# A change to a kernel

A Trainium2 kernel in raw Bass. Each change is traced through the code before it is run; then its result is given, and at the end why.

## The inputs

The reference program's inputs, by name, type and shape:

~~~text
x: float32 [128, 512]
src: int32 [4096]
dst: int32 [4096]
edge_attr_4: float32 [4096, 4]
edge_attr_8: float32 [4096, 8]
L0_gnn_ln1_w: float32 [512]
L0_gnn_ln1_b: float32 [512]
L0_gnn_w_in: float32 [1536, 512]
L0_gnn_b_in: float32 [1536]
L0_gnn_w_out: float32 [512, 512]
L0_gnn_b_out: float32 [512]
L0_gnn_ln2_w: float32 [512]
L0_gnn_ln2_b: float32 [512]
L0_gnn_w1: float32 [2048, 512]
L0_gnn_b1: float32 [2048]
L0_gnn_w2: float32 [512, 2048]
L0_gnn_b2: float32 [512]
L1_gnn_W_up0: float32 [128, 128]
L1_gnn_W_up1: float32 [128, 128]
L1_gnn_W_mlp1: float32 [8, 64]
L1_gnn_W_mlp2: float32 [64, 64]
L1_gnn_W_mlp3: float32 [64, 64]
L1_gnn_W_mlp4: float32 [64, 512]
L1_gnn_W_out0: float32 [256, 128]
L1_gnn_W_out1: float32 [256, 128]
L2_gnn_W1: float32 [512, 1024]
L2_gnn_b1: float32 [1024]
L2_gnn_W2: float32 [1024, 512]
L2_gnn_b2: float32 [512]
L2_gnn_eps: float32 [1]
L3_gnn_W1: float32 [512, 64]
L3_gnn_b1: float32 [64]
L3_gnn_W2: float32 [64, 512]
L3_gnn_b2: float32 [512]
~~~

## The kernel

This version passes the check below. Parts that the changes do not touch are left out, as marked.

~~~python
import concourse.bass as bass
from concourse import mybir
from contextlib import ExitStack
N = 128
D = 512
DB = D // 128
E = 4096
EC = E // 128
SB = 4
SBC = EC // SB
HALF = 512
H = 8
DH = D // H
F0 = 4 * D
F0B = F0 // 128
F2 = 2 * D
F2B = F2 // 128
F3 = 64
MUL = 128
RB = 8
HID = 64
EPS = 1e-5
NEG = -1e9
SILU_2MOM = 1.679177
AVG_NEIGH = 10.0
T_SOFT, T_NORM2, T_H1 = 12, 22, 29
POOL_OH = 10
WARM = 11
UNROLL = 4
C_BQK, C_BV, C_LN1W, C_LN1B, C_LN2W, C_LN2B = 0, 8, 12, 16, 20, 24
C_B1, C_L2B1, C_EPS, C_Y = 28, 44, 52, 53
C_ALL = C_Y + 4 * EC
def gnn_stack(nc, x_d, cols_d, idx_d, srow_d, feat_d, wm1_d, wm23_d, w4_d, brow_d, b31_d,
              wqk_d, wv_d, wout_d, w1_d, w2_d, wup_d, wo_d, l2w1_d, l2w2_d, l3w1_d, l3w2_d, out_d):
    f32, bf16, f32r, i32 = mybir.dt.float32, mybir.dt.bfloat16, mybir.dt.float32r, mybir.dt.int32
    ALU, ACT, AX = mybir.AluOpType, mybir.ActivationFunctionType, mybir.AxisListType
    ctx = ExitStack()
    with ctx:
        base = (nc.sbuf_base + 63) // 64 * 64
        size = {f32: 4, f32r: 4, i32: 4, bf16: 2}
        def at(name, offset, shape, dt):
            return nc.alloc_sbuf_tensor_at(name, shape, dt, offset=offset)
        cursor = [base]
        def sb(name, shape, dt):
            n = size[dt]
            for s in shape[1:]:
                n *= s
            t = at(name, cursor[0], shape, dt)
            cursor[0] += (n + 63) // 64 * 64
            return t
# ... lines 51 to 53 left out
        o_wv = cursor[0]
        wv = sb("wv", [128, DB, D], f32)
        wout = sb("wout", [128, DB, D], f32)
        l2w2 = at("l2w2", o_wv, [128, F2B, D], f32)
        o_w1 = cursor[0]
        w1 = sb("w1", [128, 4, DB, 512], f32)
        o_w2 = cursor[0]
        w2 = sb("w2", [128, F0B, D], f32)
        wup = sb("wup", [128, 2, MUL], f32)
        wo = sb("wo", [128, 4, MUL], f32)
        wm1 = sb("wm1", [2 * RB, 128], f32)
        wm23 = sb("wm23", [128, 2, 128], f32)
        w4 = sb("w4", [128, 4 * MUL], f32)
        w4hi = sb("w4hi", [128, 4 * MUL], f32r)
        w4lo = sb("w4lo", [128, 4 * MUL], f32r)
        l3w1 = sb("l3w1", [128, DB, F3], f32)
        l3w2 = sb("l3w2", [F3 + 1, D], f32)
        o_tpw = cursor[0]
        tpw = sb("tpw", [128, EC, 4 * MUL], f32)
        chunk_bytes = 4 * MUL * 4
        stk = [at(f"stk{s}", o_tpw + (26 + 2 * s) * chunk_bytes, [128, 2, HALF], f32r) for s in range(3)]
        stk.append(sb("stk3", [128, 2, HALF], f32r))
        qkT = at("qkT", o_tpw + 20 * chunk_bytes, [128, 8, 128], f32)
        prob = at("prob", o_tpw + 22 * chunk_bytes, [128, H, 128], f32)
        probT = at("probT", o_tpw + 24 * chunk_bytes, [128, H, 128], f32)
        hid0T = at("hid0T", o_wqk, [128, F0B, 128], f32)
        feat = at("feat", o_w1, [2 * RB, SB, HALF], f32)
        hid = [at(f"hid{i}", o_w1 + (i + 1) * 4 * SB * HALF, [128, SB, HALF], f32) for i in range(2)]
        ohs = at("ohs", o_w2, [128, EC, 128], bf16)
        ohd = at("ohd", o_w2 + EC * 256, [128, EC, 128], bf16)
        o = o_w1
        gsel = [at(f"gsel{i}", o + i * 512, [128, 128], f32r) for i in range(UNROLL)]
        o += UNROLL * 512
        oh = [at(f"oh{i}", o + i * 512, [128, 128], f32) for i in range(UNROLL)]
        o += UNROLL * 512
        ysel = [at(f"ysel{i}", o + i * 2048, [128, 4, 128], f32) for i in range(UNROLL)]
        o += UNROLL * 2048
        tdot = [at(f"tdot{i}", o + i * 512, [128, 128], f32) for i in range(2)]
        o += 1024
        src_i = at("src_i", o, [128, E], i32)
        assert o + 4 * E <= o_w2
        xup_hi = at("xup_hi", o_w2, [128, D], f32r)
        xup_lo = at("xup_lo", o_w2 + 2048, [128, D], f32r)
        msg = at("msg", o_w2 + 4096, [128, 8, 128], f32)
        msgT = at("msgT", o_w2 + 8192, [128, 8, 128], f32)
        hid2T = at("hid2T", o_w2 + 12288, [128, F2B, 128], f32)
        prod = [at(f"prod{i}", o_w2 + 16384 + i * 3072, [128, 6, 128], f32) for i in range(UNROLL)]
        assert 16384 + UNROLL * 3072 <= 4 * F0B * D
        warm = sb("warm", [128, D], bf16)
        cols = sb("cols", [128, C_ALL], f32)
        idx_i = sb("idx_i", [128, 2, EC], i32)
        end_f = sb("end_f", [128, 2, EC], f32)
# ... lines 106 to 108 left out
        iota_row = sb("iota_row", [128, 128], f32)
        iota_rb = sb("iota_rb", [128, 128], bf16)
        iota_p = sb("iota_p", [128, 1], f32)
# ... lines 112 to 122 left out
        xr = sb("xr", [128, D], f32)
        un = sb("un", [128, D], f32)
        hT = sb("hT", [128, DB, 128], f32)
        stats = sb("stats", [128, 6], f32)
        mv = sb("mv", [128, 2], f32)
        ve = sb("ve", [128, 1], f32)
        rstd = sb("rstd", [128, 1], f32)
# ... lines 130 to 137 left out
        P = [ctx.enter_context(nc.psum_tensor(f"bank{i}", [128, 512], f32)) for i in range(8)]
        def sem(name):
            return ctx.enter_context(nc.semaphore(name))
        in_x, in_cols, in_idx, in_srow, in_feat, in_wm = (sem(f"in_{n}") for n in ("x", "cols", "idx", "srow", "feat", "wm"))
        in_w4, in_brow, in_wqk, in_wv, in_wout = (sem(f"in_{n}") for n in ("w4", "brow", "wqk", "wv", "wout"))
# ... lines 143 to 146 left out
        consts_ready, iota_cast, zeroed, idx_cast = (
            sem(n) for n in ("consts_ready", "iota_cast", "zeroed", "idx_cast"))
# ... lines 149 to 151 left out
        rad_mm, rad_act, split_ready, w4_split = sem("rad_mm"), sem("rad_act"), sem("split_ready"), sem("w4_split")
        hi_ready, tpw_mm, tpw_act, tpw_dve = sem("hi_ready"), sem("tpw_mm"), sem("tpw_act"), sem("tpw_dve")
# ... lines 154 to 158 left out
        o_mm, o_ready, proj_mm, hb_ready, xr_ready = (
            sem("o_mm"), sem("o_ready"), sem("proj_mm"), sem("hb_ready"), sem("xr_ready"))
        up_mm, up_act, up_dve, down_mm, res_ready = sem("up_mm"), sem("up_act"), sem("up_dve"), sem("down_mm"), sem("res_ready")
        lift_mm, lift_hi, lift_ready = sem("lift_mm"), sem("lift_hi"), sem("lift_ready")
        gsel_ready, oh_ready, ysel_ready = sem("gsel_ready"), sem("oh_ready"), sem("ysel_ready")
        gathered, t_steps, prod_ready, scattered = sem("gathered"), sem("t_steps"), sem("prod_ready"), sem("scattered")
        msg_dve, msg_act, msgT_mm, msgT_dve, msgT_act = (
            sem("msg_dve"), sem("msg_act"), sem("msgT_mm"), sem("msgT_dve"), sem("msgT_act"))
        l1_mm, l1_done = sem("l1_mm"), sem("l1_done")
# ... lines 168 to 171 left out
        by_dve = (4, 5, 7, 8)
        def taken(c):
            n = sum(1 for k in by_dve if k <= c)
            return (tpw_dve, n) if c in by_dve else (tpw_act, c + 1 - n)
        def y_of(c, m):
            return cols[:, bass.ds(C_Y + 4 * c + m, 1)]
        block = ctx.enter_context(nc.Block())
        @block.sync
        def _(sp):
            sp.dma_start(xs[:, :], x_d).then_inc(in_x, 16)
            sp.dma_start(idx_i[:, :, :], idx_d).then_inc(in_idx, 16)
            sp.dma_start(cols[:, :], cols_d).then_inc(in_cols, 16)
            sp.dma_start(w4[:, :], w4_d).then_inc(in_w4, 16)
            sp.dma_start(wqk[:, :, :], wqk_d).then_inc(in_wqk, 16)
            sp.dma_start(wv[:, :, :], wv_d).then_inc(in_wv, 16)
            sp.dma_start(brow[:, :, :], brow_d.partition_broadcast(128)).then_inc(in_brow, 16)
            sp.dma_start(wout[:, :, :], wout_d).then_inc(in_wout, 16)
            sp.dma_start(wup[:, :, :], wup_d).then_inc(in_small, 16)
            sp.dma_start(wo[:, :, :], wo_d).then_inc(in_small, 16)
            sp.dma_start(l3w1[:, :, :], l3w1_d).then_inc(in_small, 16)
            sp.dma_start(l3w2[:, :], l3w2_d).then_inc(in_small, 16)
            sp.dma_start(b31[:, :], b31_d.partition_broadcast(128)).then_inc(in_small, 16)
            sp.wait_ge(rad_mm, 12)
            sp.wait_ge(split_ready, 2 * SB)
            for j in range(4):
                sp.dma_start(w1[:, j, :, :], w1_d[:, j, :, :]).then_inc(in_w1[j], 16)
            sp.wait_ge(counts_mm, 2)
            for j in range(4):
                sp.dma_start(w2[:, 4 * j:4 * j + 4, :], w2_d[:, 4 * j:4 * j + 4, :]).then_inc(in_w2[j], 16)
            sp.wait_ge(up_mm, F0B)
            sp.dma_start(src_i[:, :], srow_d.partition_broadcast(128)).then_inc(in_srow, 16)
            sp.wait_ge(down_mm, 1)
            sp.dma_start(l2w1[:, :, :], l2w1_d).then_inc(in_l2w1, 16)
            sp.wait_ge(proj_mm, 1)
            sp.dma_start(l2w2[:, :, :], l2w2_d).then_inc(in_l2w2, 16)
            for g in range(2):
                half = slice(g * 256, g * 256 + 256)
                sp.wait_ge(out_ready, g + 1)
                sp.dma_start(out_d[:, half], un[:, half]).then_inc(out_sent, 16)
            sp.wait_ge(out_sent, 32)
        @block.gpsimd
        def _(pool):
            pool.memset(neghalf[:, :], -0.5).then_inc(consts_ready, 1)
            pool.iota(iota_row[:, :], pattern=[[1, 128]], base=0, channel_multiplier=0,
                      allow_small_or_imprecise_dtypes=True).then_inc(consts_ready, 1)
            pool.iota(iota_p[:, :], pattern=[[1, 1]], base=0, channel_multiplier=1,
                      allow_small_or_imprecise_dtypes=True).then_inc(consts_ready, 1)
            pool.memset(ident[:, :], 0.0).then_inc(zeroed, 1)
            pool.wait_ge(zeroed, 1)
            pool.affine_select(out=ident[:, :], in_=ident[:, :], compare_op=ALU.not_equal, fill=1.0,
                               base=0, pattern=[[-1, 128]], channel_multiplier=1).then_inc(consts_ready, 1)
            def root(n):
                pool.wait_ge(var_ready, n)
                pool.tensor_tensor(rstd[:, :], ve[:, :], neghalf[:, :], ALU.pow).then_inc(rstd_ready, 1)
            pool.wait_ge(consts_ready, 4)
            root(1)
            root(2)
            pool.wait_ge(idx_cast, 1)
            for c in range(EC - POOL_OH, EC):
                pool.tensor_scalar(ohd[:, c, :], iota_row[:, :], end_f[:, 1, c:c + 1], None,
                                   ALU.is_equal).then_inc(onehots_pool, 1)
            pool.wait_ge(h_ready, 1)
            pool.wait_ge(in_brow, 16)
# ... lines 235 to 237 left out
            pool.wait_ge(xr_ready, 1)
            pool.wait_ge(hb_ready, 2)
            pool.tensor_tensor(xs[:, :], xs[:, :], xr[:, :], ALU.add).then_inc(hb_ready, 1)
            root(4)
            pool.wait_ge(up_mm, F0B)
            pool.wait_ge(in_srow, 16)
            pool.wait_ge(idx_cast, 1)
            for c in range(EC):
                b = c % UNROLL
                if c >= UNROLL:
                    pool.wait_ge(gathered, c - UNROLL + 1)
                pool.tensor_scalar(gsel[b][:, :], src_i[:, c * 128:(c + 1) * 128], iota_p[:, :], None,
                                   ALU.is_equal).then_inc(gsel_ready, 1)
                if c >= UNROLL:
                    pool.wait_ge(scattered, c - UNROLL + 1)
                pool.tensor_scalar(oh[b][:, :], iota_row[:, :], end_f[:, 1, c:c + 1], None,
                                   ALU.is_equal).then_inc(oh_ready, 1)
            root(5)
            pool.wait_ge(h_ready, 5)
            pool.tensor_tensor(xs[:, :], xs[:, :], brow[:, 2, :], ALU.add).then_inc(hb2_ready, 1)
            pool.wait_ge(rstd_ready, 5)
            pool.tensor_scalar(un[:, :], hn[:, :], rstd[:, :], None, ALU.mult).then_inc(hb2_ready, 1)
            pool.wait_ge(hb2_ready, 2)
            pool.tensor_tensor(xs[:, :], xs[:, :], un[:, :], ALU.add).then_inc(hb2_ready, 1)
            root(6)
        @block.scalar
        def _(act):
# ... lines 265 to 268 left out
            def radial(layer):
                for s in range(SB):
                    act.wait_ge(rad_mm, SB * layer + s + 1)
                    scale = RB ** -0.5 if layer == 0 else SILU_2MOM * HID ** -0.5
                    act.activation(hid[layer % 2][:, s, :], P[4 + s][:, :], ACT.Silu,
                                   scale=scale).then_inc(rad_act, 1)
            def tpw_out(cs):
                for c in cs:
                    if c not in by_dve:
                        act.wait_ge(tpw_mm, c + 1)
                        act.activation(tpw[:, c, :], P[4 + c % 4][:, :], ACT.Copy,
                                       scale=SILU_2MOM * HID ** -0.5).then_inc(tpw_act, 1)
            def xn_out(w, b):
                for j in (2, 3):
                    act.activation(hT[:, j, :], P[1][:, (j - 2) * 128:(j - 1) * 128], ACT.Identity,
                                   scale=cols[:, w + j:w + j + 1],
                                   bias=cols[:, b + j:b + j + 1]).then_inc(hT_act, 1)
            radial(0)
            act.wait_ge(in_cols, 16)
# ... lines 288 to 292 left out
            for s in range(SB):
                act.activation(stk[s][0:64, 0, :], hid[0][0:64, s, :], ACT.Copy).then_inc(hi_ready, 1)
                act.activation(stk[s][64:128, 1, :], hid[0][64:128, s, :], ACT.Copy).then_inc(hi_ready, 1)
            act.wait_ge(v_mm, 1)
            act.activation(vn[:, :], P[0][:, :], ACT.Copy).then_inc(v_ready, 1)
            act.preload_act_table(ACT.Exp)
            tpw_out(range(0, 3))
# ... lines 300 to 308 left out
            act.wait_ge(probT_mm, 2)
            act.activation(probT[:, 4:8, :], P[1][:, :], ACT.Copy).then_inc(probT_act, 1)
            tpw_out(range(T_SOFT, T_NORM2))
            act.wait_ge(hT_ready, 2)
            xn_out(C_LN2W, C_LN2B)
            for j in range(1, F0B, 2):
                act.wait_ge(up_mm, j + 1)
                act.activation(hid0T[:, j, :], P[j % 3][:, 0:128], ACT.Relu,
                               bias=cols[:, C_B1 + j:C_B1 + j + 1]).then_inc(up_act, 1)
            tpw_out(range(T_NORM2, T_H1))
            act.wait_ge(hT_ready, 3)
            act.activation(hT[:, 2:4, :], P[1][:, 0:256], ACT.Copy).then_inc(hT_act, 1)
            tpw_out(range(T_H1, EC))
            def weigh(c, k, first):
                act.wait_ge(oh_ready, c + 1)
                if not first:
                    act.wait_ge(scattered, c - UNROLL + 1)
                for m in range(4):
                    last = act.activation(ysel[k][:, m, :], oh[k][:, :], ACT.Copy, scale=y_of(c, m))
                last.then_inc(ysel_ready, 1)
            for k in range(UNROLL):
                weigh(k, k, True)
            with act.Fori(1, EC // UNROLL) as i:
                for k in range(UNROLL):
                    weigh(i * UNROLL + k, k, False)
            act.wait_ge(scattered, EC)
            act.activation(msg[:, 4:7, :], P[7][:, 0:384], ACT.Copy).then_inc(msg_act, 1)
            act.activation(msg[:, 7, :], P[7][:, 384:512], ACT.Copy, scale=3.0 ** -0.5).then_inc(msg_act, 1)
            act.wait_ge(msgT_mm, 2)
            act.activation(msgT[:, 4:8, :], P[1][:, :], ACT.Copy).then_inc(msgT_act, 1)
            for j in range(1, F2B, 2):
                act.wait_ge(up2_mm, j + 1)
                act.activation(hid2T[:, j, :], P[(1, 2, 4, 5)[j % 4]][:, 0:128], ACT.Relu,
                               bias=cols[:, C_L2B1 + j:C_L2B1 + j + 1]).then_inc(up2_act, 1)
            act.wait_ge(hT_ready, 4)
            act.activation(hT[:, 2:4, :], P[1][:, 0:256], ACT.Copy).then_inc(hT_act, 1)
        @block.vector
        def _(dve):
            chained = [0]
            def link(ins):
                chained[0] += 1
                ins.then_inc(dve_chain, 1)
                dve.wait_ge(dve_chain, chained[0])
            def stat(src):
                link(dve.bn_stats(stats[:, :], src))
                link(dve.bn_aggr(mv[:, :], stats[:, :]))
                dve.tensor_scalar(ve[:, :], mv[:, 1:2], EPS, None, ALU.add).then_inc(var_ready, 1)
            def relu_norm(n):
                stat(xs[:, :])
                link(dve.tensor_scalar(hn[:, :], xs[:, :], mv[:, 0:1], 0.0, ALU.subtract, ALU.max))
                dve.wait_ge(rstd_ready, n)
                ins = dve.tensor_scalar(hn[:, :], hn[:, :], rstd[:, :], None, ALU.mult)
                ins.then_inc(h_ready, 1)
            def relu_center():
                stat(xs[:, :])
                dve.tensor_scalar(hn[:, :], xs[:, :], mv[:, 0:1], 0.0, ALU.subtract, ALU.max).then_inc(h_ready, 1)
            def affine_norm(src, n):
                stat(src)
                dve.wait_ge(rstd_ready, n)
                dve.tensor_scalar(zn[:, :], src, mv[:, 0:1], rstd[:, :], ALU.subtract, ALU.mult)\
                   .then_inc(h_ready, 1)
            def tpw_out(*cs):
                for c in cs:
                    assert c in by_dve
                    dve.wait_ge(tpw_mm, c + 1)
                    dve.tensor_scalar(tpw[:, c, :], P[4 + c % 4][:, :], SILU_2MOM * HID ** -0.5, None,
                                      ALU.mult).then_inc(tpw_dve, 1)
            dve.memset(warm[:, :], 0.0).then_inc(warm_ready, 1)
            dve.wait_ge(in_x, 16)
            relu_norm(1)
# ... lines 379 to 382 left out
            dve.wait_ge(in_idx, 16)
            dve.tensor_copy(end_f[:, :, :], idx_i[:, :, :]).then_inc(idx_cast, 1)
            dve.wait_ge(idx_cast, 1)
            def onehot(k, t, cs):
                for c in cs:
                    dve.tensor_scalar(t[:, c, :], iota_rb[:, :], end_f[:, k, c:c + 1], None,
                                      ALU.is_equal).then_inc(onehots, 1)
            onehot(0, ohs, range(12))
            dve.wait_ge(in_cols, 16)
            dve.wait_ge(hT_ready, 1)
            for j in (0, 1):
                dve.tensor_scalar(hT[:, j, :], P[0][:, j * 128:(j + 1) * 128],
                                  cols[:, C_LN1W + j:C_LN1W + j + 1], cols[:, C_LN1B + j:C_LN1B + j + 1],
                                  ALU.mult, ALU.add).then_inc(hT_dve, 1)
            dve.wait_ge(in_w4, 16)
            link(dve.tensor_copy(w4hi[:, :], w4[:, :]))
            dve.tensor_tensor(w4lo[:, :], w4[:, :], w4hi[:, :], ALU.subtract).then_inc(w4_split, 1)
            onehot(0, ohs, range(12, EC))
            onehot(1, ohd, range(EC - POOL_OH))
            for s in range(SB):
                h = hid[0][:, s, :]
                dve.wait_ge(hi_ready, 2 * s + 1)
                dve.tensor_tensor(stk[s][64:128, 0, :], h[0:64, :], stk[s][0:64, 0, :],
                                  ALU.subtract).then_inc(split_ready, 1)
                dve.wait_ge(hi_ready, 2 * s + 2)
                dve.tensor_tensor(stk[s][0:64, 1, :], h[64:128, :], stk[s][64:128, 1, :],
                                  ALU.subtract).then_inc(split_ready, 1)
            for g in range(2):
                dve.wait_ge(qk_mm, g + 1)
# ... lines 412 to 416 left out
            link(dve.tensor_tensor(adj[:, :], P[1][:, 0:128], ident[:, :], ALU.add))
            dve.tensor_scalar(eps1[:, :], cols[:, C_EPS:C_EPS + 1], 1.0, None, ALU.add).then_inc(dve_chain, 1)
            link(dve.tensor_scalar(mask[:, :], adj[:, :], 0.5, NEG, ALU.is_lt, ALU.mult))
            chained[0] += 1
            dve.wait_ge(dve_chain, chained[0])
            dve.scalar_tensor_tensor(out=cnt_sd[:, :], in0=ident[:, :], scalar=eps1[:, :], in1=P[1][:, 0:128],
                                     op0=ALU.mult, op1=ALU.add).then_inc(counts_ready, 1)
            dve.tensor_tensor(cnt_ds[:, :], P[1][:, 128:256], ident[:, :], ALU.add).then_inc(counts_ready, 1)
            for g in range(2):
# ... lines 426 to 432 left out
                dve.tensor_scalar(smax[:, 4 * g:4 * g + 4], smax[:, 4 * g:4 * g + 4], -1.0, None,
                                  ALU.mult).then_inc(max_ready, 1)
            tpw_out(4, 5)
            for g in range(2):
                dve.wait_ge(exp_ready, 4 * g + 4)
                link(dve.reciprocal(srec[:, 4 * g:4 * g + 4], ssum[:, 4 * g:4 * g + 4]))
                for b in range(4):
                    s = 4 * g + b
                    dve.tensor_scalar(prob[:, s, :], prob[:, s, :], srec[:, s:s + 1], None,
                                      ALU.mult).then_inc(prob_ready, 1)
                if g == 0:
                    tpw_out(7, 8)
# ... lines 445 to 447 left out
            dve.tensor_tensor(oT[:, :, :], P[2][:, :].rearrange("p (b n) -> p b n", b=4),
                              cols[:, C_BV:C_BV + 4].unsqueeze(2).broadcast_to([128, 4, 128]),
                              ALU.add).then_inc(o_ready, 1)
            dve.wait_ge(proj_mm, 1)
            dve.wait_ge(hb_ready, 1)
            dve.tensor_tensor(xr[:, :], P[3][:, :], un[:, :], ALU.add).then_inc(xr_ready, 1)
# ... lines 454 to 456 left out
            for j in (0, 1):
                dve.tensor_scalar(hT[:, j, :], P[0][:, j * 128:(j + 1) * 128],
                                  cols[:, C_LN2W + j:C_LN2W + j + 1], cols[:, C_LN2B + j:C_LN2B + j + 1],
                                  ALU.mult, ALU.add).then_inc(hT_dve, 1)
            for j in range(0, F0B, 2):
                dve.wait_ge(up_mm, j + 1)
                dve.tensor_scalar(hid0T[:, j, :], P[j % 3][:, 0:128], cols[:, C_B1 + j:C_B1 + j + 1], 0.0,
                                  ALU.add, ALU.max).then_inc(up_dve, 1)
            dve.wait_ge(down_mm, 1)
            dve.wait_ge(hb_ready, 3)
            dve.tensor_tensor(xs[:, :], P[3][:, :], xs[:, :], ALU.add).then_inc(res_ready, 1)
            dve.wait_ge(res_ready, 1)
# ... lines 469 to 475 left out
            dve.scalar_tensor_tensor(out=xup_lo[:, :], in0=P[2][:, :], scalar=nscale[:, :], in1=xup_hi[:, :],
                                     op0=ALU.mult, op1=ALU.subtract).then_inc(lift_ready, 1)
            def messages(c, k, first):
                b = k % 2
                g, p, t = P[k], prod[k], tdot[b]
                w = tpw[:, bass.ds(c, 1), :].rearrange("p a (q u) -> p (a q) u", q=4)
                dve.wait_ge(gathered, c + 1)
                if not first:
                    dve.wait_ge(scattered, c - UNROLL + 1)
                dve.tensor_scalar(t[:, :], g[:, 128:256], y_of(c, 1), None, ALU.mult).then_inc(t_steps, 1)
                dve.tensor_tensor(p[:, 0:5:4, :], g[:, 0:128].unsqueeze(1).broadcast_to([128, 2, 128]),
                                  w[:, 0:2, :], ALU.mult)
                dve.wait_ge(t_steps, 3 * c + 1)
                dve.scalar_tensor_tensor(out=t[:, :], in0=g[:, 256:384], scalar=y_of(c, 2), in1=t[:, :],
                                         op0=ALU.mult, op1=ALU.add).then_inc(t_steps, 1)
                dve.wait_ge(t_steps, 3 * c + 2)
                dve.scalar_tensor_tensor(out=t[:, :], in0=g[:, 384:512], scalar=y_of(c, 3), in1=t[:, :],
                                         op0=ALU.mult, op1=ALU.add).then_inc(t_steps, 1)
                dve.tensor_tensor(p[:, 1:4, :], g[:, 128:512].rearrange("p (m u) -> p m u", m=3),
                                  w[:, 2:3, :].broadcast_to([128, 3, 128]), ALU.mult)
                dve.wait_ge(t_steps, 3 * c + 3)
                dve.tensor_tensor(p[:, 5, :], t[:, :], w[:, 3, :], ALU.mult).then_inc(prod_ready, 1)
            for k in range(UNROLL):
                messages(k, k, True)
            with dve.Fori(1, EC // UNROLL) as i:
                for k in range(UNROLL):
                    messages(i * UNROLL + k, k, False)
            dve.wait_ge(scattered, EC)
            dve.tensor_copy(msg[:, 0:4, :], P[6][:, :].rearrange("p (b n) -> p b n", b=4)).then_inc(msg_dve, 1)
            dve.wait_ge(msgT_mm, 1)
            dve.tensor_copy(msgT[:, 0:4, :], P[0][:, :].rearrange("p (b n) -> p b n", b=4)).then_inc(msgT_dve, 1)
            dve.wait_ge(l1_mm, 1)
            final = (2 * MUL) ** -0.5 / AVG_NEIGH
            dve.scalar_tensor_tensor(out=xs[:, 0:128], in0=P[4][:, 0:128], scalar=final, in1=xs[:, 0:128],
                                     op0=ALU.mult, op1=ALU.add).then_inc(l1_done, 1)
            xv = xs[:, 128:512].rearrange("p (v m) -> p m v", m=3)
            dve.scalar_tensor_tensor(out=xv, in0=P[4][:, 128:512].rearrange("p (m v) -> p m v", m=3),
                                     scalar=final, in1=xv, op0=ALU.mult, op1=ALU.add).then_inc(l1_done, 1)
            dve.wait_ge(l1_done, 2)
            relu_center()
            dve.wait_ge(rstd_ready, 5)
            dve.tensor_scalar(cnt_n[:, :], cnt_sd[:, :], rstd[:, :], None, ALU.mult).then_inc(h_ready, 1)
            dve.wait_ge(rst_mm, 1)
            dve.tensor_copy(hT[:, :, :], P[0][:, :].rearrange("p (b n) -> p b n", b=4)).then_inc(rst_ready, 1)
# ... lines 520 to 533 left out
            link(dve.scalar_tensor_tensor(out=r3[:, 0:F3], in0=P[2][:, 0:F3], scalar=rstd[:, :], in1=b31[:, :],
                                          op0=ALU.mult, op1=ALU.add))
            dve.tensor_scalar(r3[:, 0:F3], r3[:, 0:F3], 0.0, None, ALU.max).then_inc(r3_ready, 1)
            dve.wait_ge(z3_mm, 1)
            dve.tensor_copy(zT[:, :], P[4][0:F3 + 1, 0:128]).then_inc(z3_ready, 1)
# ... lines 539 to 543 left out
        def _(pe):
            def transposes(src, n, dsts, signal):
                for j in range(n):
                    last = pe.transpose(dsts[j], src[j], ident[:, :])
                last.then_inc(signal, 1)
            def radial(layer):
                for s in range(SB):
                    if layer == 0:
                        pe.matmul(P[4 + s][:, :], wm1[:, :], feat[:, s, :], start=True, stop=True).then_inc(rad_mm, 1)
                    else:
                        pe.wait_ge(rad_act, SB * (layer - 1) + s + 1)
                        pe.matmul(P[4 + s][:, :], wm23[:, layer - 1, :], hid[(layer - 1) % 2][:, s, :],
                                  start=True, stop=True).then_inc(rad_mm, 1)
            def paths(cs):
                for c in cs:
                    s, half, col = c // SBC, c % SBC // 4, c % 4 * 128
                    if c >= 4:
                        pe.wait_ge(*taken(c - 4))
                    h = stk[s][:, half, col:col + 128]
                    pe.matmul(P[4 + c % 4][:, :], h, w4hi[:, :], start=True, stop=False)
                    pe.matmul(P[4 + c % 4][:, :], h, w4lo[:, :], start=False, stop=True).then_inc(tpw_mm, 1)
            def blocks(src):
                return [src[:, j * 128:(j + 1) * 128] for j in range(4)]
# ... lines 567 to 635 left out
            def down(j):
                if j % 4 == 0:
                    pe.wait_ge(in_w2[j // 4], 16)
                if j % 2:
                    pe.wait_ge(up_act, j // 2 + 1)
                else:
                    pe.wait_ge(up_dve, j // 2 + 1)
                return pe.matmul(P[3][:, :], hid0T[:, j, :], w2[:, j, :], start=j == 0, stop=j == F0B - 1)
            for f in range(F0B):
                if f % 4 == 0:
                    pe.wait_ge(in_w1[f // 4], 16)
                for j in range(DB):
                    last = pe.matmul(P[f % 3][:, 0:128], w1[:, f // 4, j, f % 4 * 128:(f % 4 + 1) * 128],
                                     hT[:, j, :], start=j == 0, stop=j == DB - 1, skip_group_check=True)
                last.then_inc(up_mm, 1)
                if f >= 2:
                    down(f - 2)
            down(F0B - 2)
            down(F0B - 1).then_inc(down_mm, 1)
            paths(range(T_NORM2, T_H1))
            pe.wait_ge(in_small, 80)
# ... lines 657 to 666 left out
            pe.wait_ge(lift_ready, 1)
            pe.wait_ge(*taken(EC - 1))
            def gather(c, k, first):
                pe.wait_ge(gsel_ready, c + 1)
                if not first:
                    pe.wait_ge(prod_ready, c - UNROLL + 1)
                pe.matmul(P[k][:, :], gsel[k][:, :], xup_hi[:, :], start=True, stop=False)
                pe.matmul(P[k][:, :], gsel[k][:, :], xup_lo[:, :], start=False, stop=True).then_inc(gathered, 1)
            def scatter(c, k, first, last):
                p, y = prod[k], ysel[k]
                pe.wait_ge(ysel_ready, c + 1)
                pe.wait_ge(prod_ready, c + 1)
                pe.matmul(P[6][:, :], y[:, 0, :], p[:, 0:4, :], start=first, stop=last, skip_group_check=True)
                for m in range(3):
                    pe.matmul(P[7][:, m * 128:(m + 1) * 128], y[:, m + 1, :], p[:, 4, :],
                              start=first and m == 0, stop=last, skip_group_check=True)
                pe.matmul(P[7][:, 384:512], oh[k][:, :], p[:, 5, :], start=False, stop=last,
                          skip_group_check=True).then_inc(scattered, 1)
            for k in range(UNROLL):
                gather(k, k, True)
                if k >= 2:
                    scatter(k - 2, k - 2, k == 2, False)
            with pe.Fori(1, EC // UNROLL) as i:
                for k in range(UNROLL):
                    gather(i * UNROLL + k, k, False)
                    scatter(i * UNROLL + (k - 2), (k - 2) % UNROLL, False, False)
            scatter(EC - 2, UNROLL - 2, False, False)
            scatter(EC - 1, UNROLL - 1, False, True)
            pe.wait_ge(msg_dve, 1)
            for j in range(4):
                last = pe.transpose(P[0][:, j * 128:(j + 1) * 128], msg[:, j, :], ident[:, :])
# ... lines 698 to 718 left out
            def down2(j):
                if j % 2:
                    pe.wait_ge(up2_act, j // 2 + 1)
                else:
                    pe.wait_ge(up2_dve, j // 2 + 1)
                return pe.matmul(P[3][:, :], hid2T[:, j, :], l2w2[:, j, :], start=j == 0, stop=j == F2B - 1)
# ... lines 725 to 731 left out
            down2(F2B - 2)
            down2(F2B - 1).then_inc(down2_mm, 1)
            pe.wait_ge(h_ready, 7)
            transposes(blocks(hn), 4, two_banks, hT_ready)
# ... lines 736 to 740 left out
            pe.wait_ge(r3_ready, 2)
            pe.matmul(P[4][0:F3 + 1, 0:128], r3[:, :], cnt_ds[:, :], start=True, stop=True).then_inc(z3_mm, 1)
            pe.wait_ge(z3_ready, 1)
            for g in range(2):
                pe.matmul(P[5 + g][:, 0:256], zT[:, :], l3w2[:, g * 256:g * 256 + 256],
                          start=True, stop=True).then_inc(out_mm, 1)
def kernel(**inputs):
    import numpy as np
# ... lines 749 to 752 left out
    def per_partition(v):
        return v.reshape(-1, 128).T
    def k_major(w):
        return w.reshape(-1, 128, w.shape[1]).transpose(1, 0, 2)
    def twice(w):
        r, c = w.shape
        t = np.zeros((2 * r, 2 * c), w.dtype)
        t[:r, :c] = w
        t[r:, c:] = w
        return t
# ... lines 763 to 767 left out
    arrays = {
# ... lines 769 to 776 left out
        'feat': a['edge_attr_8'].reshape(SB, 2, HALF, RB).transpose(1, 3, 0, 2).reshape(2 * RB, SB, HALF),
        'wm1': twice(a['L1_gnn_W_mlp1']),
        'wm23': np.stack([twice(a['L1_gnn_W_mlp2']), twice(a['L1_gnn_W_mlp3'])], 1),
        'w4': np.concatenate([a['L1_gnn_W_mlp4']] * 2, 0),
        'brow': np.concatenate([a['L0_gnn_b_out'], a['L0_gnn_b2'], a['L2_gnn_b2']]),
        'b31': a['L3_gnn_b1'],
        'wqk': k_major(w_in[:2 * D].T),
# ... lines 784 to 796 left out
    args = [nc.dram_tensor(k, v.shape, _mybir.dt.from_np(v.dtype), kind="ExternalInput").ap() for k, v in arrays.items()]
    out = nc.dram_tensor("out", (N, D), _mybir.dt.float32, kind="ExternalOutput").ap()
# ... lines 799 to 802 left out
~~~

## The check

Each version is built for the chip and then run in the instruction-level simulator with its race detector on. The run must end, and the outputs must be finite and agree with the reference within bounds. A version can fail by a data race, a semaphore race, a deadlock, NaN or inf, wrong values, a read of memory that it has not written, or a refusal by the build. The simulator fills memory that was never written with NaN and refuses most reads of bytes that still belong to an earlier tile.

## Change 1, to the kernel above

~~~diff
--- before.py
+++ after.py
@@ -27,6 +27,8 @@
 POOL_OH = 10
 WARM = 11
 UNROLL = 4
+PATH_SCALE = SILU_2MOM * HID ** -0.5
+LAG = 3
 C_BQK, C_BV, C_LN1W, C_LN1B, C_LN2W, C_LN2B = 0, 8, 12, 16, 20, 24
 C_B1, C_L2B1, C_EPS, C_Y = 28, 44, 52, 53
 C_ALL = C_Y + 4 * EC
@@ -54,7 +56,8 @@
         o_wv = cursor[0]
         wv = sb("wv", [128, DB, D], f32)
         wout = sb("wout", [128, DB, D], f32)
-        l2w2 = at("l2w2", o_wv, [128, F2B, D], f32)
+        oh = at("oh", o_wv, [128, EC, 128], f32)
+        oh_r = at("oh_r", o_wv, [128, EC, 128], f32r)
         o_w1 = cursor[0]
         w1 = sb("w1", [128, 4, DB, 512], f32)
         o_w2 = cursor[0]
@@ -63,7 +66,9 @@
         wo = sb("wo", [128, 4, MUL], f32)
         wm1 = sb("wm1", [2 * RB, 128], f32)
         wm23 = sb("wm23", [128, 2, 128], f32)
+        o_w4 = cursor[0]
         w4 = sb("w4", [128, 4 * MUL], f32)
+        gsel = [at(f"gsel{i}", o_w4 + i * 512, [128, 128], f32r) for i in range(UNROLL)]
         w4hi = sb("w4hi", [128, 4 * MUL], f32r)
         w4lo = sb("w4lo", [128, 4 * MUL], f32r)
         l3w1 = sb("l3w1", [128, DB, F3], f32)
@@ -76,29 +81,33 @@
         qkT = at("qkT", o_tpw + 20 * chunk_bytes, [128, 8, 128], f32)
         prob = at("prob", o_tpw + 22 * chunk_bytes, [128, H, 128], f32)
         probT = at("probT", o_tpw + 24 * chunk_bytes, [128, H, 128], f32)
+        l2w2 = at("l2w2", o_tpw, [128, F2B, D], f32)
+        assert F2B == 8
+        msg = at("msg", o_tpw + 8 * chunk_bytes, [128, 8, 128], f32)
+        msgT = at("msgT", o_tpw + 10 * chunk_bytes, [128, 8, 128], f32)
+        hid2T = at("hid2T", o_tpw + 12 * chunk_bytes, [128, F2B, 128], f32)
         hid0T = at("hid0T", o_wqk, [128, F0B, 128], f32)
         feat = at("feat", o_w1, [2 * RB, SB, HALF], f32)
         hid = [at(f"hid{i}", o_w1 + (i + 1) * 4 * SB * HALF, [128, SB, HALF], f32) for i in range(2)]
         ohs = at("ohs", o_w2, [128, EC, 128], bf16)
         ohd = at("ohd", o_w2 + EC * 256, [128, EC, 128], bf16)
         o = o_w1
-        gsel = [at(f"gsel{i}", o + i * 512, [128, 128], f32r) for i in range(UNROLL)]
+        ysel = [at(f"ysel{i}", o + i * 1536, [128, 3, 128], f32) for i in range(UNROLL)]
+        o += UNROLL * 1536
+        tdot = [at(f"tdot{i}", o + i * 512, [128, 128], f32) for i in range(UNROLL)]
         o += UNROLL * 512
-        oh = [at(f"oh{i}", o + i * 512, [128, 128], f32) for i in range(UNROLL)]
-        o += UNROLL * 512
-        ysel = [at(f"ysel{i}", o + i * 2048, [128, 4, 128], f32) for i in range(UNROLL)]
-        o += UNROLL * 2048
-        tdot = [at(f"tdot{i}", o + i * 512, [128, 128], f32) for i in range(2)]
-        o += 1024
         src_i = at("src_i", o, [128, E], i32)
         assert o + 4 * E <= o_w2
         xup_hi = at("xup_hi", o_w2, [128, D], f32r)
         xup_lo = at("xup_lo", o_w2 + 2048, [128, D], f32r)
-        msg = at("msg", o_w2 + 4096, [128, 8, 128], f32)
-        msgT = at("msgT", o_w2 + 8192, [128, 8, 128], f32)
-        hid2T = at("hid2T", o_w2 + 12288, [128, F2B, 128], f32)
-        prod = [at(f"prod{i}", o_w2 + 16384 + i * 3072, [128, 6, 128], f32) for i in range(UNROLL)]
-        assert 16384 + UNROLL * 3072 <= 4 * F0B * D
+        o = o_w2 + 4096
+        prod = [at(f"prod{i}", o + i * 3072, [128, 6, 128], f32) for i in range(UNROLL)]
+        o += UNROLL * 3072
+        ac_hi = [at(f"ac_hi{i}", o + i * 2048, [128, 512], f32r) for i in range(UNROLL)]
+        o += UNROLL * 2048
+        ac_lo = [at(f"ac_lo{i}", o + i * 2048, [128, 512], f32r) for i in range(UNROLL)]
+        o += UNROLL * 2048
+        assert o <= o_w2 + 4 * F0B * D
         warm = sb("warm", [128, D], bf16)
         cols = sb("cols", [128, C_ALL], f32)
         idx_i = sb("idx_i", [128, 2, EC], i32)
@@ -123,6 +132,7 @@
         xr = sb("xr", [128, D], f32)
         un = sb("un", [128, D], f32)
         hT = sb("hT", [128, DB, 128], f32)
+        y0s = sb("y0s", [128, EC], f32)
         stats = sb("stats", [128, 6], f32)
         mv = sb("mv", [128, 2], f32)
         ve = sb("ve", [128, 1], f32)
@@ -161,6 +171,8 @@
         up_mm, up_act, up_dve, down_mm, res_ready = sem("up_mm"), sem("up_act"), sem("up_dve"), sem("down_mm"), sem("res_ready")
         lift_mm, lift_hi, lift_ready = sem("lift_mm"), sem("lift_hi"), sem("lift_ready")
         gsel_ready, oh_ready, ysel_ready = sem("gsel_ready"), sem("oh_ready"), sem("ysel_ready")
+        y0s_ready, y0_in = sem("y0s_ready"), sem("y0_in")
+        t0_ready, ac_ready, ac_rounded, ac_left = sem("t0_ready"), sem("ac_ready"), sem("ac_rounded"), sem("ac_left")
         gathered, t_steps, prod_ready, scattered = sem("gathered"), sem("t_steps"), sem("prod_ready"), sem("scattered")
         msg_dve, msg_act, msgT_mm, msgT_dve, msgT_act = (
             sem("msg_dve"), sem("msg_act"), sem("msgT_mm"), sem("msgT_dve"), sem("msgT_act"))
@@ -173,6 +185,8 @@
         def taken(c):
             n = sum(1 for k in by_dve if k <= c)
             return (tpw_dve, n) if c in by_dve else (tpw_act, c + 1 - n)
+        def path_views(c):
+            return (tpw[:, c, :].rearrange("p (q u) -> p q u", q=4), P[4 + c % 4][:, :].rearrange("p (q u) -> p q u", q=4))
         def y_of(c, m):
             return cols[:, bass.ds(C_Y + 4 * c + m, 1)]
         block = ctx.enter_context(nc.Block())
@@ -202,7 +216,7 @@
             sp.dma_start(src_i[:, :], srow_d.partition_broadcast(128)).then_inc(in_srow, 16)
             sp.wait_ge(down_mm, 1)
             sp.dma_start(l2w1[:, :, :], l2w1_d).then_inc(in_l2w1, 16)
-            sp.wait_ge(proj_mm, 1)
+            sp.wait_ge(prod_ready, F2B)
             sp.dma_start(l2w2[:, :, :], l2w2_d).then_inc(in_l2w2, 16)
             for g in range(2):
                 half = slice(g * 256, g * 256 + 256)
@@ -238,20 +252,27 @@
             pool.wait_ge(xr_ready, 1)
             pool.wait_ge(hb_ready, 2)
             pool.tensor_tensor(xs[:, :], xs[:, :], xr[:, :], ALU.add).then_inc(hb_ready, 1)
+            pool.wait_ge(proj_mm, 1)
+            for c in range(EC):
+                pool.tensor_scalar(oh_r[:, c, :], iota_row[:, :], end_f[:, 1, c:c + 1], None,
+                                   ALU.is_equal).then_inc(oh_ready, 1)
             root(4)
-            pool.wait_ge(up_mm, F0B)
             pool.wait_ge(in_srow, 16)
-            pool.wait_ge(idx_cast, 1)
+            pool.wait_ge(w4_split, 1)
+            def select(c):
+                if c >= UNROLL:
+                    pool.wait_ge(gathered, c - UNROLL + 1)
+                pool.tensor_scalar(gsel[c % UNROLL][:, :], src_i[:, c * 128:(c + 1) * 128], iota_p[:, :], None,
+                                   ALU.is_equal).then_inc(gsel_ready, 1)
+            for c in range(UNROLL):
+                select(c)
             for c in range(EC):
                 b = c % UNROLL
-                if c >= UNROLL:
-                    pool.wait_ge(gathered, c - UNROLL + 1)
-                pool.tensor_scalar(gsel[b][:, :], src_i[:, c * 128:(c + 1) * 128], iota_p[:, :], None,
-                                   ALU.is_equal).then_inc(gsel_ready, 1)
-                if c >= UNROLL:
-                    pool.wait_ge(scattered, c - UNROLL + 1)
-                pool.tensor_scalar(oh[b][:, :], iota_row[:, :], end_f[:, 1, c:c + 1], None,
-                                   ALU.is_equal).then_inc(oh_ready, 1)
+                pool.wait_ge(ac_rounded, c + 1)
+                pool.tensor_tensor(ac_lo[b][:, :], prod[b][:, 1:5, :].rearrange("p q u -> p (q u)"), ac_hi[b][:, :],
+                                   ALU.subtract).then_inc(ac_left, 1)
+                if c + UNROLL < EC:
+                    select(c + UNROLL)
             root(5)
             pool.wait_ge(h_ready, 5)
             pool.tensor_tensor(xs[:, :], xs[:, :], brow[:, 2, :], ALU.add).then_inc(hb2_ready, 1)
@@ -276,8 +297,13 @@
                 for c in cs:
                     if c not in by_dve:
                         act.wait_ge(tpw_mm, c + 1)
-                        act.activation(tpw[:, c, :], P[4 + c % 4][:, :], ACT.Copy,
-                                       scale=SILU_2MOM * HID ** -0.5).then_inc(tpw_act, 1)
+                        if c < T_NORM2:
+                            act.activation(tpw[:, c, :], P[4 + c % 4][:, :], ACT.Copy,
+                                           scale=PATH_SCALE).then_inc(tpw_act, 1)
+                        else:
+                            w, q = path_views(c)
+                            act.activation(w[:, 1:3, :], q[:, 1:3, :], ACT.Copy, scale=y0s[:, c:c + 1])
+                            act.activation(w[:, 0:4:3, :], q[:, 0:4:3, :], ACT.Copy, scale=PATH_SCALE).then_inc(tpw_act, 1)
             def xn_out(w, b):
                 for j in (2, 3):
                     act.activation(hT[:, j, :], P[1][:, (j - 2) * 128:(j - 1) * 128], ACT.Identity,
@@ -315,22 +341,34 @@
                 act.wait_ge(up_mm, j + 1)
                 act.activation(hid0T[:, j, :], P[j % 3][:, 0:128], ACT.Relu,
                                bias=cols[:, C_B1 + j:C_B1 + j + 1]).then_inc(up_act, 1)
+            act.wait_ge(y0s_ready, 1)
             tpw_out(range(T_NORM2, T_H1))
             act.wait_ge(hT_ready, 3)
             act.activation(hT[:, 2:4, :], P[1][:, 0:256], ACT.Copy).then_inc(hT_act, 1)
             tpw_out(range(T_H1, EC))
             def weigh(c, k, first):
-                act.wait_ge(oh_ready, c + 1)
+                act.wait_ge(gathered, c + 1)
+                act.activation(tdot[k][:, :], P[k][:, 128:256], ACT.Copy, scale=y_of(c, 1)).then_inc(t0_ready, 1)
                 if not first:
                     act.wait_ge(scattered, c - UNROLL + 1)
-                for m in range(4):
-                    last = act.activation(ysel[k][:, m, :], oh[k][:, :], ACT.Copy, scale=y_of(c, m))
+                one = oh[:, bass.ds(c, 1), :].rearrange("p a n -> p (a n)")
+                for m in range(3):
+                    last = act.activation(ysel[k][:, m, :], one, ACT.Copy, scale=y_of(c, m + 1))
                 last.then_inc(ysel_ready, 1)
+            def rounded(c, k):
+                act.wait_ge(ac_ready, c + 1)
+                act.activation(ac_hi[k][:, :], prod[k][:, 1:5, :].rearrange("p q u -> p (q u)"),
+                               ACT.Copy).then_inc(ac_rounded, 1)
+            act.wait_ge(oh_ready, EC)
             for k in range(UNROLL):
                 weigh(k, k, True)
+                if k >= 1:
+                    rounded(k - 1, k - 1)
             with act.Fori(1, EC // UNROLL) as i:
                 for k in range(UNROLL):
                     weigh(i * UNROLL + k, k, False)
+                    rounded(i * UNROLL + (k - 1), (k - 1) % UNROLL)
+            rounded(EC - 1, UNROLL - 1)
             act.wait_ge(scattered, EC)
             act.activation(msg[:, 4:7, :], P[7][:, 0:384], ACT.Copy).then_inc(msg_act, 1)
             act.activation(msg[:, 7, :], P[7][:, 384:512], ACT.Copy, scale=3.0 ** -0.5).then_inc(msg_act, 1)
@@ -371,8 +409,17 @@
                 for c in cs:
                     assert c in by_dve
                     dve.wait_ge(tpw_mm, c + 1)
-                    dve.tensor_scalar(tpw[:, c, :], P[4 + c % 4][:, :], SILU_2MOM * HID ** -0.5, None,
-                                      ALU.mult).then_inc(tpw_dve, 1)
+                    if c < T_NORM2:
+                        dve.tensor_scalar(tpw[:, c, :], P[4 + c % 4][:, :], PATH_SCALE, None,
+                                          ALU.mult).then_inc(tpw_dve, 1)
+                    else:
+                        w, q = path_views(c)
+                        dve.tensor_scalar(w[:, 1:3, :], q[:, 1:3, :], y0s[:, c:c + 1], None, ALU.mult)
+                        dve.tensor_scalar(w[:, 0:4:3, :], q[:, 0:4:3, :], PATH_SCALE, None, ALU.mult).then_inc(tpw_dve, 1)
+            def times_y0(c):
+                dve.wait_ge(*taken(c))
+                dve.tensor_scalar(tpw[:, c, 128:384], tpw[:, c, 128:384], cols[:, C_Y + 4 * c:C_Y + 4 * c + 1], None,
+                                  ALU.mult).then_inc(y0_in, 1)
             dve.memset(warm[:, :], 0.0).then_inc(warm_ready, 1)
             dve.wait_ge(in_x, 16)
             relu_norm(1)
@@ -394,6 +441,7 @@
                 dve.tensor_scalar(hT[:, j, :], P[0][:, j * 128:(j + 1) * 128],
                                   cols[:, C_LN1W + j:C_LN1W + j + 1], cols[:, C_LN1B + j:C_LN1B + j + 1],
                                   ALU.mult, ALU.add).then_inc(hT_dve, 1)
+            dve.tensor_scalar(y0s[:, :], cols[:, C_Y:C_Y + 4 * EC:4], PATH_SCALE, None, ALU.mult).then_inc(y0s_ready, 1)
             dve.wait_ge(in_w4, 16)
             link(dve.tensor_copy(w4hi[:, :], w4[:, :]))
             dve.tensor_tensor(w4lo[:, :], w4[:, :], w4hi[:, :], ALU.subtract).then_inc(w4_split, 1)
@@ -462,6 +510,8 @@
                 dve.wait_ge(up_mm, j + 1)
                 dve.tensor_scalar(hid0T[:, j, :], P[j % 3][:, 0:128], cols[:, C_B1 + j:C_B1 + j + 1], 0.0,
                                   ALU.add, ALU.max).then_inc(up_dve, 1)
+                for c in range(3 * j // 2, min(3 * j // 2 + 3, T_NORM2)):
+                    times_y0(c)
             dve.wait_ge(down_mm, 1)
             dve.wait_ge(hb_ready, 3)
             dve.tensor_tensor(xs[:, :], P[3][:, :], xs[:, :], ALU.add).then_inc(res_ready, 1)
@@ -476,25 +526,25 @@
             dve.scalar_tensor_tensor(out=xup_lo[:, :], in0=P[2][:, :], scalar=nscale[:, :], in1=xup_hi[:, :],
                                      op0=ALU.mult, op1=ALU.subtract).then_inc(lift_ready, 1)
             def messages(c, k, first):
-                b = k % 2
-                g, p, t = P[k], prod[k], tdot[b]
+                g, p, t = P[k], prod[k], tdot[k]
                 w = tpw[:, bass.ds(c, 1), :].rearrange("p a (q u) -> p (a q) u", q=4)
                 dve.wait_ge(gathered, c + 1)
                 if not first:
                     dve.wait_ge(scattered, c - UNROLL + 1)
-                dve.tensor_scalar(t[:, :], g[:, 128:256], y_of(c, 1), None, ALU.mult).then_inc(t_steps, 1)
-                dve.tensor_tensor(p[:, 0:5:4, :], g[:, 0:128].unsqueeze(1).broadcast_to([128, 2, 128]),
+                dve.tensor_tensor(p[:, 0:2, :], g[:, 0:128].unsqueeze(1).broadcast_to([128, 2, 128]),
                                   w[:, 0:2, :], ALU.mult)
-                dve.wait_ge(t_steps, 3 * c + 1)
+                dve.wait_ge(t0_ready, c + 1)
                 dve.scalar_tensor_tensor(out=t[:, :], in0=g[:, 256:384], scalar=y_of(c, 2), in1=t[:, :],
                                          op0=ALU.mult, op1=ALU.add).then_inc(t_steps, 1)
-                dve.wait_ge(t_steps, 3 * c + 2)
+                dve.tensor_tensor(p[:, 2:5, :], g[:, 128:512].rearrange("p (m u) -> p m u", m=3),
+                                  w[:, 2:3, :].broadcast_to([128, 3, 128]), ALU.mult).then_inc(ac_ready, 1)
+                dve.wait_ge(t_steps, 2 * c + 1)
                 dve.scalar_tensor_tensor(out=t[:, :], in0=g[:, 384:512], scalar=y_of(c, 3), in1=t[:, :],
                                          op0=ALU.mult, op1=ALU.add).then_inc(t_steps, 1)
-                dve.tensor_tensor(p[:, 1:4, :], g[:, 128:512].rearrange("p (m u) -> p m u", m=3),
-                                  w[:, 2:3, :].broadcast_to([128, 3, 128]), ALU.mult)
-                dve.wait_ge(t_steps, 3 * c + 3)
+                dve.wait_ge(t_steps, 2 * c + 2)
                 dve.tensor_tensor(p[:, 5, :], t[:, :], w[:, 3, :], ALU.mult).then_inc(prod_ready, 1)
+            dve.wait_ge(y0_in, T_NORM2)
+            dve.wait_ge(*taken(EC - 1))
             for k in range(UNROLL):
                 messages(k, k, True)
             with dve.Fori(1, EC // UNROLL) as i:
@@ -672,26 +722,27 @@
                     pe.wait_ge(prod_ready, c - UNROLL + 1)
                 pe.matmul(P[k][:, :], gsel[k][:, :], xup_hi[:, :], start=True, stop=False)
                 pe.matmul(P[k][:, :], gsel[k][:, :], xup_lo[:, :], start=False, stop=True).then_inc(gathered, 1)
-            def scatter(c, k, first, last):
-                p, y = prod[k], ysel[k]
+            def scatter(c, k):
+                p, first, last = prod[k], c == 0, c == EC - 1
                 pe.wait_ge(ysel_ready, c + 1)
                 pe.wait_ge(prod_ready, c + 1)
-                pe.matmul(P[6][:, :], y[:, 0, :], p[:, 0:4, :], start=first, stop=last, skip_group_check=True)
                 for m in range(3):
-                    pe.matmul(P[7][:, m * 128:(m + 1) * 128], y[:, m + 1, :], p[:, 4, :],
+                    pe.matmul(P[7][:, m * 128:(m + 1) * 128], ysel[k][:, m, :], p[:, 0, :],
                               start=first and m == 0, stop=last, skip_group_check=True)
-                pe.matmul(P[7][:, 384:512], oh[k][:, :], p[:, 5, :], start=False, stop=last,
+                pe.matmul(P[7][:, 384:512], oh[:, c, :], p[:, 5, :], start=False, stop=last,
+                          skip_group_check=True)
+                pe.wait_ge(ac_rounded, c + 1)
+                pe.matmul(P[6][:, :], oh_r[:, c, :], ac_hi[k][:, :], start=first, stop=False,
+                          skip_group_check=True)
+                pe.wait_ge(ac_left, c + 1)
+                pe.matmul(P[6][:, :], oh_r[:, c, :], ac_lo[k][:, :], start=False, stop=last,
                           skip_group_check=True).then_inc(scattered, 1)
-            for k in range(UNROLL):
-                gather(k, k, True)
-                if k >= 2:
-                    scatter(k - 2, k - 2, k == 2, False)
-            with pe.Fori(1, EC // UNROLL) as i:
-                for k in range(UNROLL):
-                    gather(i * UNROLL + k, k, False)
-                    scatter(i * UNROLL + (k - 2), (k - 2) % UNROLL, False, False)
-            scatter(EC - 2, UNROLL - 2, False, False)
-            scatter(EC - 1, UNROLL - 1, False, True)
+            pe.wait_ge(oh_ready, EC)
+            for c in range(EC + LAG):
+                if c < EC:
+                    gather(c, c % UNROLL, c < UNROLL)
+                if c >= LAG:
+                    scatter(c - LAG, (c - LAG) % UNROLL)
             pe.wait_ge(msg_dve, 1)
             for j in range(4):
                 last = pe.transpose(P[0][:, j * 128:(j + 1) * 128], msg[:, j, :], ident[:, :])
@@ -777,7 +828,7 @@
         'feat': a['edge_attr_8'].reshape(SB, 2, HALF, RB).transpose(1, 3, 0, 2).reshape(2 * RB, SB, HALF),
         'wm1': twice(a['L1_gnn_W_mlp1']),
         'wm23': np.stack([twice(a['L1_gnn_W_mlp2']), twice(a['L1_gnn_W_mlp3'])], 1),
-        'w4': np.concatenate([a['L1_gnn_W_mlp4']] * 2, 0),
+        'w4': np.concatenate([a['L1_gnn_W_mlp4'].reshape(-1, 4, MUL)[:, (1, 0, 2, 3)].reshape(-1, 4 * MUL)] * 2, 0),
         'brow': np.concatenate([a['L0_gnn_b_out'], a['L0_gnn_b2'], a['L2_gnn_b2']]),
         'b31': a['L3_gnn_b1'],
         'wqk': k_major(w_in[:2 * D].T),
~~~

### Trace

1. The diff, hunk by hunk.
 - Constants: `PATH_SCALE`, `LAG = 3`.
 - Buffers: `oh`/`oh_r` over `wv`+`wout`; `gsel` over `w4`; `l2w2`, `msg`, `msgT`, `hid2T` over `tpw`; `ysel` has 3 planes; four `tdot`; new `ac_hi`, `ac_lo` in `w2`; new `y0s`.
 - Semaphores: `y0s_ready`, `y0_in`, `t0_ready`, `ac_ready`, `ac_rounded`, `ac_left`.
 - sync: `l2w2` waits `prod_ready, F2B`.
 - gpsimd: all one-hots early, `select`, subtraction into `ac_lo`.
 - scalar: y0 folded into `tpw` from chunk 22, `tdot` from `P[k]`, `rounded`.
 - vector: `y0s`, `times_y0`, shorter `messages`.
 - tensor: gather/scatter unrolled with lag 3; `P[6]` fed by hi and lo.
 - host: `w4` column blocks permuted (1,0,2,3).

2. Sizes. `oh` is 32*512 = 16384 bytes, and `wv`+`wout` is 2*8192. `gsel` is 4*512 = 2048, the size of `w4`. `l2w2` is 8*512*4 = 16384, `tpw` chunks 0..7; `msg` takes 8-9, `msgT` 10-11, `hid2T` 12-13. In `w1`: 6144 + 2048 + 16384 = 24576 of 32768. In `w2`: 4096 + 12288 + 8192 + 8192 = 32768, exactly the asserted bound. SBUF grows by 128 bytes for `y0s`; the total cannot be formed from the printed lines.

3. Does Pool write `oh_r` while `wv` or `wout` is still read? `pool.wait_ge(proj_mm, 1)` precedes it, and the passing code used that same event to release this region to the `l2w2` DMA. The PE projection lines are left out. `end_f` was covered by the earlier `idx_cast` wait, `iota_row` by `consts_ready, 4`. Readers wait `oh_ready, EC` on both ACT and PE. Bytes written as f32r 0/1 and read as f32 are the same values.

4. Removed Pool waits: `up_mm, F0B`, `idx_cast` and, with the reuse of `oh[b]`, `scattered, c - UNROLL + 1`. The first guarded `gsel` and `oh` in `w1`; neither lives there now. `gsel` needs `w4` dead: its readers are the DVE copy (linked) and the subtract that increments `w4_split`, and Pool waits for it. `src_i` is still loaded after `up_mm`, and Pool waits `in_srow`.

5. Can the `l2w2` DMA hit live `tpw` chunks? `prod_ready` = 8 comes from the last instruction of `messages(7)`, the last reader of chunk 7. Earlier reads of chunks 0..7 lie before it on the FIFO DVE queue. `msg` and `hid2T` are written only after `scattered` = 32, which implies `prod_ready` = 32.

6. `times_y0`: j = 0 gives chunks 0-2, j = 2 gives 3-5, j = 12 gives 18-20, j = 14 gives only 21. That is 22 increments, matching `dve.wait_ge(y0_in, T_NORM2)`. Does `taken(c)` stall DVE in a cycle? ACT produces chunks 12..21 before `hT_ready, 2`, ahead of the up stage; PE's part of that schedule is left out. ACT folds y0 from chunk 22 on, after `y0s_ready`; it increments once per chunk, so the `tpw_act` counts stand. The DVE else-branch is never taken, as `by_dve` ends at 8.

7. Algebra. New w0 is old w1, and new w1 is old w0. `p[0]` = g0*old w1, used with the y1..y3 planes of `ysel` into `P[7]`. `p[1]` = g0*old w0*y0 and `p[2:5]` = vector*old w2*y0, used with the plain one-hot into `P[6]`. `tpw[:, c, 128:384]` is exactly w1 and w2; `0:4:3` selects 0 and 3. `p[5]` is unchanged. `ac_hi` + `ac_lo` keeps the precision of the product.

8. First trips for deadlock. Pool selects 0..3. PE gathers 0,1,2,3, then scatters 0. ACT runs weigh 0, weigh 1, rounded 0, weigh 2, rounded 1, weigh 3, rounded 2, then weigh 4. Scatter 0 needs `ysel_ready` 1, `prod_ready` 1, `ac_rounded` 1, `ac_left` 1; none needs a scatter. Gather 4 needs `gsel_ready` 5, which follows Pool's subtract 0, and `prod_ready` 1. Weigh 4 needs `gathered` 5 and `scattered` 1, both available.

9. Middle: scatter 3 comes after gather 6, which needs `gsel_ready` 7 after subtract 2. Rounded 3 follows weigh 4, so scatter 3 proceeds. In general weigh(c) needs scatter(c-4), issued before gather(c), and rounded(c-1) depends on message c-1 only. Last: PE trips 32..34 scatter 29..31; `rounded(EC - 1, UNROLL - 1)` supplies 31. ACT's loop passes 3..30. No cycle remains.

10. Reuse, chunk c against c-4. `tdot[k]` is written after `gathered` c+1; gather c waited `prod_ready` c-3, so DVE has finished the old `tdot`. DVE waited `t0_ready`, so ACT's old read of `P[k]` is also behind gather c. `ac_hi[k]` is written after weigh(c) saw `scattered` c-3. Pool's old read of it is inside that count, because PE waited `ac_left`. `ac_lo` follows through `ac_rounded`. `prod[k]` readers are PE, ACT and Pool, all behind `scattered` c-3 by PE's waits.

11. `ac_ready` sits on the `p[:, 2:5, :]` write, while `p[1]` comes from an earlier DVE instruction without an increment. The Trainium skill's PSUM page calls the VectorE queue strict FIFO, and the increment fires on completion of the later instruction, so both planes are written. `t_steps` is 2 per chunk, waits 2c+1 and 2c+2: for c = 0, 1 and 2; for c = 31, 63 and 64.

12. Accumulation flags. `P[6]` starts once at c = 0 on the hi matmul. `P[7]` starts at c = 0, m = 0; later columns find cleared bits and overwrite. `taken(31)` = `tpw_act` 28 frees banks 4..7 first.

13. Legality. Pool touches only SBUF. ACT Copy with a per-partition scale and with an f32r output are both forms already used. `oh_r` with `ac_hi` or `ac_lo` pairs f32r with f32r; `ysel` with `p[:, 0, :]` pairs f32 with f32.

14. New PSUM sharing: after `gathered` c+1, ACT reads `P[k][:, 128:256]` into `tdot`, and DVE reads `P[k][:, 0:128]` for `p[:, 0:2, :]`. Does anything order them? `t0_ready` is waited only after that DVE instruction, so no. The Trainium skill's PSUM page says two engines reading one bank and quadrant at once collide on silicon. The two are reads of disjoint columns, with no write involved; a detector of conflicting accesses meets no read-write pair. Whether the simulator counts read with read as a bank conflict is not settled by the code. Elsewhere the kernel gives ACT and DVE separate banks, which keeps this open.

15. Weighing. Values, counts, reuse, space and progress all close. The riskiest new access is the ACT read of `P[k]` beside the DVE read. Its write-after-read side is closed by `pe.wait_ge(prod_ready, c - UNROLL + 1)`; its read-read side is not ordered and would be a B if counted. With no pair involving a write left unordered, the forecast is a pass, with that bank sharing as the main doubt.

Verdict before the run: it passes the check (chance of passing: 62 in 100).

### Result

The version failed with a data race.

~~~text
PsumBankConflict: PSUM bank conflict (core 0): Activation READ(bank0) and the earlier DVE READ(bank0) both use PSUM bank 0, partitions 0-31, and nothing orders them: the earlier instruction is DVE instruction #155 and engine Activation is only synchronized with DVE instructions through #154.
Prior Instruction I-993 : DVE TensorTensor wait:S[gathered]>=1 out=[dt.float32@prod0_99_set:[[768, 128], [1, 256]]] in=[dt.float32@bank0_set:[[512, 128], [0, 2], [1, 128]], dt.float32@tpw_70_set:[[16384, 128], [1, 256]]] op=AluOpType.mult 
Current Instruction I-539 : ACT Activation wait:S[gathered]>=1 out=[dt.float32@tdot0_92_set:[[128, 128], [1, 128]]] in=[dt.float32@bank0_set+128:[[512, 128], [1, 128]], 0, dt.float32@cols_112_set+54:[[181, 128], [1, 1]], 0] func=ActivationFunctionType.Copy  update:S[t0_ready]++1
~~~

## Trying a fix

Step 14 found this: I-539 is the `tdot` copy, and I-993, DVE #155, is the `p[:, 0:2, :]` product, both on bank0. Waiting for `t0_ready` before that product orders all four DVE reads of `P[k]`; ACT needs no extra wait.

~~~diff
--- before.py
+++ after.py
@@ -532,7 +532,7 @@
                 if not first:
                     dve.wait_ge(scattered, c - UNROLL + 1)
+                dve.wait_ge(t0_ready, c + 1)
                 dve.tensor_tensor(p[:, 0:2, :], g[:, 0:128].unsqueeze(1).broadcast_to([128, 2, 128]),
                                   w[:, 0:2, :], ALU.mult)
-                dve.wait_ge(t0_ready, c + 1)
                 dve.scalar_tensor_tensor(out=t[:, :], in0=g[:, 256:384], scalar=y_of(c, 2), in1=t[:, :],
                                          op0=ALU.mult, op1=ALU.add).then_inc(t_steps, 1)
~~~

Each ACT read of `P[k]` now completes before the first DVE read of that chunk, while `gathered` and `prod_ready` keep it behind the older DVE reads. The count c + 1 is unchanged. No cycle arises: `weigh` increments `t0_ready` before its `scattered` wait, and the preceding `rounded(c - 2)` needs only message c - 2. The remaining doubt is a later fault in the new layout, hidden because the run stopped at chunk 0. Chance of passing: 85 in 100.

The patched version read memory that it had not written, or went out of bounds.

~~~text
RuntimeError: Attempt to read data for sbuf tensor oh_53 (id: 10) accessed memory that's potentially conflicting with
  - oh_r_54 (line 44, 
~~~

### A second try, on top of the first

The bank conflict at bank0 is gone, and a fault it hid now shows. The message, cut after "line 44,", refuses a read of tensor `oh_53` because `oh_r_54` occupies the same memory. Both are placed at `o_wv`, but Pool writes only `oh_r`, while `weigh` and the last `P[7]` matmul of `scatter` read `oh`. Equal bytes do not help: they belong to `oh_r`, and `oh` never has a writer. The added pair of `at` lines set this off; step 3 wrongly accepted it. Every read of the one-hot must go through the tensor that was written, and the fp32 matmul still needs an fp32 one-hot beside `p[:, 5, :]`. So `oh` goes, `weigh` reads `oh_r`, and a fourth `ysel` plane holds its plain fp32 copy for `scatter`.

~~~diff
--- before.py
+++ after.py
@@ -57,5 +57,4 @@
         wv = sb("wv", [128, DB, D], f32)
         wout = sb("wout", [128, DB, D], f32)
-        oh = at("oh", o_wv, [128, EC, 128], f32)
         oh_r = at("oh_r", o_wv, [128, EC, 128], f32r)
         o_w1 = cursor[0]
@@ -93,6 +92,6 @@
         ohd = at("ohd", o_w2 + EC * 256, [128, EC, 128], bf16)
         o = o_w1
-        ysel = [at(f"ysel{i}", o + i * 1536, [128, 3, 128], f32) for i in range(UNROLL)]
-        o += UNROLL * 1536
+        ysel = [at(f"ysel{i}", o + i * 2048, [128, 4, 128], f32) for i in range(UNROLL)]
+        o += UNROLL * 2048
         tdot = [at(f"tdot{i}", o + i * 512, [128, 128], f32) for i in range(UNROLL)]
         o += UNROLL * 512
@@ -352,5 +351,6 @@
                 if not first:
                     act.wait_ge(scattered, c - UNROLL + 1)
-                one = oh[:, bass.ds(c, 1), :].rearrange("p a n -> p (a n)")
+                one = oh_r[:, bass.ds(c, 1), :].rearrange("p a n -> p (a n)")
+                act.activation(ysel[k][:, 3, :], one, ACT.Copy)
                 for m in range(3):
                     last = act.activation(ysel[k][:, m, :], one, ACT.Copy, scale=y_of(c, m + 1))
@@ -730,5 +730,5 @@
                     pe.matmul(P[7][:, m * 128:(m + 1) * 128], ysel[k][:, m, :], p[:, 0, :],
                               start=first and m == 0, stop=last, skip_group_check=True)
-                pe.matmul(P[7][:, 384:512], oh[:, c, :], p[:, 5, :], start=False, stop=last,
+                pe.matmul(P[7][:, 384:512], ysel[k][:, 3, :], p[:, 5, :], start=False, stop=last,
                           skip_group_check=True)
                 pe.wait_ge(ac_rounded, c + 1)
~~~

No read of `oh` remains, and 0 and 1 survive the copy exactly. Plane 3 is written behind the same `scattered` wait and ahead of the same `ysel_ready` increment as the other planes, so no count moves. Region `w1` now takes 8192 + 2048 + 16384 = 26624 of 32768 bytes. The new risk is an activation that reads f32r, a form with no printed example; a further hidden fault also remains possible, since the scatter stage may not have run yet. Chance of passing: 80 in 100.

The patched version passed the check.

The run confirms the order on `P[k]` and reads of the one-hot through `oh_r`, together; neither is proven alone, and the patched version was not run on a chip. The first patch cures the bank fault without excess order, giving up the overlap of ACT's copy with DVE's first product. The second answers a rule of the simulator and removes no fault that a chip would meet; it gives up the three-plane `ysel`, adding one ACT copy per chunk. That the last `P[7]` matmul "still needs an fp32 one-hot" was not tested.

## Why change 1 failed

The deciding rule is on the Trainium skill's PSUM page: two different engines in one bank and quadrant at once collide, reads against reads included, disjoint columns too. In the starting kernel DVE alone read `P[k]` in this loop, since ACT took its input from `oh`.

The second fault falls under a rule of the simulator: bytes belong to the tensor that wrote them last, and most reads through another tensor over them are refused, this one included. In the starting kernel each `oh[b]` was written and read through one fp32 tensor.

A chip would be harmed by the first whenever the reads overlap: the page reports `PSUM_COLLISION`, status 1004 and mostly wrong data for colliding readers. The second would read the same bytes there, 0 and 1. This kernel on a chip: not run.

The trace in hindsight. Step 14 found the exact pair and then left it open: "Whether the simulator counts read with read as a bank conflict is not settled by the code." The page cited in that step lists ScalarE-read with VectorE-read, at disjoint columns, as raising the error on 20/20 executes. That was a strong reason to forecast a failure, and step 15 repeated the error by treating the absence of a write as a reason to pass. Step 14's "Elsewhere the kernel gives ACT and DVE separate banks" is too broad: both engines read `P[j % 3]` and `P[4 + c % 4]` at different times, kept apart by the semaphores that PE waits on before it rewrites a bank.

Step 3 is right that the bytes have the same values as f32r and f32, but it stopped there. It did not ask whether the simulator allows `oh` to be read when only `oh_r` was written. Step 13 likewise checked the dtypes and not the tensor behind each read.

Step 9 is loose: "rounded(c-1) depends on message c-1 only" holds for its own wait, but ACT's queue also puts it behind weigh(c), as the step itself notes for chunk 3. The first try's "needs only message c - 2" is loose in the same way; the order still progresses. Step 10's claims about reuse of `P[k]` against gather c hold, and the patched version relies on them.

To carry over. When a change moves part of a PSUM bank's evacuation to a second engine, check that semaphores order the two engines' accesses to that bank in the same 32-partition quadrant, even when both only read and their columns are disjoint. When it places two tensors over the same bytes, check that each read goes through the tensor that wrote them, because the simulator refuses most other reads.
